# A change to a kernel

A Trainium2 kernel in raw Bass. Each change is traced through the code before it is run; then its result is given, and at the end why.

## The inputs

From the reference program:

~~~python
kernel_name = 'mk_xattn_ffn_d4_seqx_r4_8c924f'
~~~

The reference program's inputs, by name, type and shape:

~~~text
x: float32 [2, 1024, 256]
ctx_1024: float32 [2, 77, 256]
mask_BxS2_bf0: bool [2, 77]
mask_Bx1xSxS2_fk0: float32 [2, 1, 1024, 77]
L0_xattn_Wq: float32 [256, 256]
L0_xattn_bq: float32 [256]
L0_xattn_Wk: float32 [256, 256]
L0_xattn_bk: float32 [256]
L0_xattn_Wv: float32 [256, 256]
L0_xattn_bv: float32 [256]
L0_xattn_Wo: float32 [256, 256]
L0_xattn_bo: float32 [256]
L0_ffn_kernel: bfloat16 [256, 256]
L0_ffn_input_scale: float32 [1]
L0_ffn_kernel_scale: float32 [1]
L0_ffn_bias: bfloat16 [256]
L1_xattn_Wq: float32 [1024, 256]
L1_xattn_Wk: float32 [1024, 256]
L1_xattn_Wv: float32 [1024, 256]
L1_xattn_Wu: float32 [256, 1024]
L1_xattn_bu: float32 [256]
L1_xattn_qn_w: float32 [64]
L1_xattn_qn_b: float32 [64]
L1_xattn_kn_w: float32 [64]
L1_xattn_kn_b: float32 [64]
L1_ffn_router_w: float32 [8, 256]
L1_ffn_w1: float32 [8, 1024, 256]
L1_ffn_w2: float32 [8, 256, 1024]
L2_xattn_w1: float32 [256, 1024]
L2_xattn_b1: float32 [1024]
L2_xattn_w2: float32 [1024, 256]
L2_xattn_b2: float32 [256]
L2_xattn_g1: float32 [256]
L2_xattn_beta1: float32 [256]
L2_xattn_g2: float32 [256]
L2_xattn_beta2: float32 [256]
L2_xattn_g3: float32 [256]
L2_xattn_beta3: float32 [256]
L2_ffn_wg: float32 [256, 8]
L2_ffn_w1: float32 [8, 256, 512]
L2_ffn_w3: float32 [8, 256, 512]
L2_ffn_w2: float32 [8, 512, 256]
L3_xattn_Wq: float32 [256, 256]
L3_xattn_bq: float32 [256]
L3_xattn_Wk: float32 [256, 256]
L3_xattn_bk: float32 [256]
L3_xattn_Wv: float32 [256, 256]
L3_xattn_bv: float32 [256]
L3_xattn_Wo: float32 [256, 256]
L3_xattn_bo: float32 [256]
L3_ffn_clip_x: float32 [1]
L3_ffn_clip_down: float32 [1]
L3_ffn_w_gate: float32 [704, 256]
L3_ffn_w_up: float32 [704, 256]
L3_ffn_w_down: float32 [256, 704]
~~~

## The kernel

This version passes the check below. Parts that the changes do not touch are left out, as marked.

~~~python
from contextlib import ExitStack
import concourse.bass as bass
from concourse import mybir
F32 = mybir.dt.float32
F32R = mybir.dt.float32r
BF16 = mybir.dt.bfloat16
I32 = mybir.dt.int32
U8 = mybir.dt.uint8
ALU = mybir.AluOpType
ACT = mybir.ActivationFunctionType
AX = mybir.AxisListType
RMAX = bass.bass_isa.ReduceOp.max
P = 128
D = 256
KC = D // P
T = 2048
NT = T // P
B = 2
G = 4
GT = G * P
NG = NT // G
# ... lines 22 to 29 left out
E = 8
# ... lines 31 to 36 left out
QUARTER = P // 4
# ... lines 38 to 41 left out
        def sb(name, shape, dt=F32):
            return ctx.enter_context(nc.sbuf_tensor("ww_" + name, shape, dt))
        self.nc, self.i = nc, i
        sem = Semaphores(nc, ctx, "ww_")
# ... lines 46 to 99 left out
        def sb(name, shape, dt=F32):
            return ctx.enter_context(self.nc.sbuf_tensor("wk_" + name, shape, dt))
# ... lines 102 to 104 left out
        def sb(name, shape, dt=F32):
            return ctx.enter_context(self.nc.sbuf_tensor("wk_" + name, shape, dt))
# ... lines 107 to 114 left out
        self.ktmp, self.kvar, self.first = sb("ktmp", [H, CK]), sb("kvar", [H, CK]), sb("first", [1, P])
        self.ps = ctx.enter_context(self.nc.psum_tensor("wk_ps", [P, 2, BANK], F32))
# ... lines 117 to 212 left out
        for rows, fs in ((P, slice(0, FC - 1)), (LAST, slice(FC - 1, FC))):
            self.nc.scalar.copy(self.vw_hi[0:rows, b, fs, :], self.vw[0:rows, b, fs, :]).then_inc(ready, 1)
    def values_lo(self, b, lo, hi, ready):
        for rows, fs in ((P, slice(lo, min(hi, FC - 1))), (LAST, slice(FC - 1, FC))):
# ... lines 217 to 248 left out
    scale, width = WIDE ** -0.5, 2 * KEYS
    with ExitStack() as ctx:
        def sb(name, shape, dt=F32):
            return ctx.enter_context(nc.sbuf_tensor("L1_" + name, shape, dt))
        sem = Semaphores(nc, ctx, "L1_")
# ... lines 254 to 257 left out
        hT = spare[:, G * D:G * D + 2 * D].rearrange("p (n c t) -> p n c t", n=2, c=KC)
# ... lines 259 to 262 left out
        mv = small[:, P:P + 2 * NT].rearrange("p (t s) -> p t s", t=NT)
        qvar, qtmp, ssq = (small[:, (2 + m) * P:(2 + m) * P + 2 * H] for m in range(3))
        qrstd = small[:, 5 * P:5 * P + 4 * H].rearrange("p (n h) -> p n h", n=2)
        mx, den = (small[:, (6 + m) * P:(6 + m) * P + 3 * H].rearrange("p (n h) -> p n h", n=3) for m in range(2))
        pad, var, rstd, tmp = sb("pad", [P, 1]), sb("var", [P, NT]), sb("rstd", [P, NT]), sb("tmp", [P, NT])
# ... lines 268 to 274 left out
        ps = ctx.enter_context(nc.psum_tensor("L1_ps", [P, 8, BANK], F32))
        h_ready, h_later, hT_hi_ready, hT_lo_ready = sem("h_ready"), sem("h_later"), sem("hT_hi"), sem("hT_lo")
# ... lines 277 to 280 left out
        s_psum, s_taken, biased, max_ready, shifted = (sem("s_psum"), sem("s_taken"), sem("biased"), sem("max_ready"),
                                                       sem("shifted"))
# ... lines 283 to 654 left out
        self.scale, self.constants = 16 ** -0.5, constants
class Chain:
    def __init__(self, eng, sem, base=0, pad=None):
        self.eng, self.sem, self.base, self.pad, self.n = eng, sem, base, pad, 0
# ... lines 659 to 661 left out
    def wait(self):
        if not isinstance(self.base, int) or self.base + self.n:
            self.eng.wait_ge(self.sem, self.base + self.n)
# ... lines 665 to 667 left out
def spread(ap, axis, shape):
    return ap.unsqueeze(axis).broadcast_to(shape)
# ... lines 670 to 691 left out
    chain(nc.vector.scalar_tensor_tensor(out=t, in0=t, scalar=-0.703952253, in1=v, op0=ALU.mult, op1=ALU.mult))
    chain.wait()
    chain(nc.vector.scalar_tensor_tensor(out=r, in0=t, scalar=1.68191391, in1=r, op0=ALU.add, op1=ALU.mult))
# ... lines 695 to 697 left out
    chain(nc.vector.scalar_tensor_tensor(out=t, in0=t, scalar=CUBIC, in1=v, op0=ALU.mult, op1=ALU.mult))
    chain.wait()
    chain(nc.vector.scalar_tensor_tensor(out=t, in0=t, scalar=CUBIC * -10.0 / 3.0, in1=t, op0=ALU.add, op1=ALU.mult))
    chain.wait()
    chain(nc.vector.scalar_tensor_tensor(out=r, in0=t, scalar=1.875, in1=r, op0=ALU.add, op1=ALU.mult))
class Norm:
    STEPS = G + 3 + RSQRT_STEPS
    def __init__(self, nc, ctx, tag):
        def sb(name, shape):
            return ctx.enter_context(nc.sbuf_tensor(tag + name, shape, F32))
        self.nc = nc
        self.st, self.mv, self.pad = sb("st", [P, G, 6]), sb("mv", [P, G, 2]), sb("pad", [P, 1])
        self.var, self.rstd, self.tmp = sb("var", [P, G]), sb("rstd", [P, G]), sb("tmp", [P, G])
# ... lines 711 to 743 left out
def fp8_product(nc, k, i, keys):
    with ExitStack() as ctx:
        def sb(name, shape, dt=F32):
            return ctx.enter_context(nc.sbuf_tensor("f8_" + name, shape, dt))
        sem = Semaphores(nc, ctx, "f8_")
# ... lines 749 to 755 left out
        bias = sb("bias", [P, D], BF16)
        ident = sb("ident", [P, P], BF16)
        st, mv, pad = sb("st", [P, NT, 6]), sb("mv", [P, NT, 2]), sb("pad", [P, 1])
        var, rstd, tmp = sb("var", [P, NT]), sb("rstd", [P, NT]), sb("tmp", [P, NT])
# ... lines 760 to 768 left out
        loaded, weights_ready = sem("loaded"), sem("weights_ready")
# ... lines 770 to 849 left out
        def _(act):
            def scaled(g):
# ... lines 852 to 854 left out
                nc.scalar.activation(hf[:, g % 2], hb[:, g % 2].rearrange("p u d -> p (u d)"), ACT.Copy,
                                     scale=inverse[:, 0:1]).then_inc(hf_ready, 1)
# ... lines 857 to 861 left out
            def outputs(g):
                for half in range(2):
# ... lines 864 to 866 left out
                    nc.scalar.activation(y[:, g % 2, 2 * half:2 * half + 2, :], ps_y[:, half, :, 0:D], ACT.Copy,
                                         scale=product[:, 0:1]).then_inc(y_ready, 1)
# ... lines 869 to 924 left out
def route(nc, k, tag, hT, router, probs):
    with ExitStack() as ctx:
        def sb(name, shape, dt=F32):
            return ctx.enter_context(nc.sbuf_tensor(tag + name, shape, dt))
        sem = Semaphores(nc, ctx, tag)
        h = sb("rh", [P, NT, D])
        hg = sb("rhg", [P, KC, GT])
        rw = sb("rw", [P, KC, E])
        mx = sb("rmx", [P, NT])
        den = sb("rden", [P, NT])
        ps_t = ctx.enter_context(nc.psum_tensor(tag + "ps_rt", [P, KC, GT], F32))
        ps_l = ctx.enter_context(nc.psum_tensor(tag + "ps_rl", [P, NT * E], F32))
        norm = Norm(nc, ctx, tag + "r_")
        split = isinstance(hT, tuple)
        loaded, h_ready, hT_psum = sem("r_loaded"), sem("r_h_ready"), sem("r_hT_psum")
        hT_ready, hg_ready, hi_ready = sem("r_hT_ready"), sem("r_hg_ready"), sem("r_hi_ready")
        logits_group, logits_psum = sem("r_logits_group"), sem("r_logits_psum")
        max_ready, shifted, exp_ready, chain_sem = sem("r_max"), sem("r_shifted"), sem("r_exp"), sem("r_chain")
# ... lines 943 to 947 left out
        def _(dve):
# ... lines 949 to 959 left out
            logits = ps_l[:].rearrange("p (t e) -> p t e", e=E)
# ... lines 961 to 970 left out
        def _(act):
            with act.Fori(0, NG) as g:
                act.wait_ge(hT_psum, g + 1)
                nc.scalar.copy(hg[:], ps_t[:]).then_inc(hg_ready, 1)
                if split:
                    nc.scalar.copy(hT[0][:, :, bass.ts(g, GT)], ps_t[:]).then_inc(hi_ready, 1)
                else:
                    nc.scalar.copy(hT[:, :, bass.ts(g, GT)], ps_t[:]).then_inc(hT_ready, 1)
            act.wait_ge(shifted, 1)
            nc.scalar.activation(probs[:], probs[:], ACT.Exp).then_inc(exp_ready, 1)
        @block.tensor
        def _(pe):
            pe.wait_ge(loaded, 16)
            for g in range(NG):
                if g:
                    pe.wait_ge(hT_ready, g)
                for u in range(G):
                    pe.wait_ge(h_ready, g * G + u + 1)
# ... lines 989 to 991 left out
                ins.then_inc(hT_psum, 1)
# ... lines 993 to 998 left out
            ins.then_inc(logits_psum, 1)
# ... lines 1000 to 1004 left out
SLOTS = 2 * TILES
HEAD_FILL = 12
LOADS = 2
def top2_experts(nc, k, i):
    with ExitStack() as ctx:
        def sb(name, shape, dt=F32):
            return ctx.enter_context(nc.sbuf_tensor("t2_" + name, shape, dt))
        sem = Semaphores(nc, ctx, "t2_")
        rows = nc.dram_tensor("t2_rows", (ROWS, D), F32, kind="Internal").ap()
        total = nc.dram_tensor("t2_total", (ROWS, D), F32, kind="Internal").ap()
        ps = ctx.enter_context(nc.psum_tensor("t2_ps", [P, 8, BANK], F32))
        experts = sb("experts", [P, TILES], I32)
        index = sb("index", [P, SLOTS], I32)
# ... lines 1018 to 1043 left out
        with ExitStack() as early:
            dispatch_to_tiles(nc, k, i, early, sem, ps, rows, total, experts, index, slot_gate,
# ... lines 1046 to 1061 left out
        hT_psum, hT_hi_ready, hT_lo_ready = sem("hT_psum"), sem("hT_hi_ready"), sem("hT_lo_ready")
# ... lines 1063 to 1078 left out
        def _(pool):
            def gather(j):
                if j >= 3:
                    pool.wait_ge(hT_psum, j - 2)
# ... lines 1083 to 1099 left out
        def _(pe):
            def turn(j):
                pe.wait_ge(gathered[j % 3], 32 * (j // 3 + 1))
                if j >= 2:
                    pe.wait_ge(hT_lo_ready, j - 1)
                for u in range(2):
                    for kc in range(KC):
                        ins = nc.tensor.transpose(ps_t(j)[:, kc, u * P:(u + 1) * P], hg[:, j % 3, u, kc * P:(kc + 1) * P],
                                                  k.ident[:])
                ins.then_inc(hT_psum, 1)
# ... lines 1110 to 1147 left out
        def _(act):
            def rows_hi(j):
                act.wait_ge(hT_psum, j + 1)
                if j >= 2:
                    act.wait_ge(h_psum, (j - 1) * H2)
                nc.scalar.copy(hT_hi[:, j % 2], ps_t(j)).then_inc(hT_hi_ready, 1)
            def weights_hi(j):
# ... lines 1155 to 1157 left out
                nc.scalar.copy(w1_hi[:, j % 2], w1_in[:, j % 2]).then_inc(w1_hi_ready, 1)
# ... lines 1159 to 1161 left out
                nc.scalar.copy(w2_hi[:, j % 2], w2_in[:, j % 2]).then_inc(w2_hi_ready, 1)
# ... lines 1163 to 1178 left out
        def _(dve):
# ... lines 1180 to 1199 left out
            for j in range(TILES):
# ... lines 1201 to 1203 left out
                for q in range(H2):
                    dve.wait_ge(act_hi_ready, j * H2 + q + 1)
                    dve.wait_ge(whole_ready, j * H2 + q + 1)
                    nc.vector.tensor_tensor(act_lo[:, j % 2, 2 * q:2 * q + 2, :], whole[:, q % 2],
                                            act_hi[:, j % 2, 2 * q:2 * q + 2, :].bitcast(F32), ALU.subtract
# ... lines 1209 to 1217 left out
def dispatch_to_tiles(nc, k, i, ctx, sem, ps, rows, total, experts, index, slot_gate, experts_ready, index_ready,
                      rows_stored, load_weights, gather_rows):
    def sb(name, shape, dt=F32):
# ... lines 1221 to 1228 stand in the diff
    mv = sb("mv", [P, NT, 2])
    var, rstd, tmp, pad = sb("var", [P, NT]), sb("rstd", [P, NT]), sb("tmp", [P, NT]), sb("pad", [P, 1])
    empty = sb("empty", [P, 2, D])
    before8, before, ones = sb("before8", [P, E, E]), sb("before", [P, P]), sb("ones", [P, P], BF16)
    before_b = sb("before_b", [P, P], BF16)
    equal, others, second = sb("equal", [P, NT, E]), sb("others", [P, NT, E]), sb("second", [P, NT, E])
    earlier = sb("earlier", [P, E])
# ... lines 1236 to 1239 left out
    tiles, first, last = sb("tiles", [P, E]), sb("first", [P, E]), sb("last", [P, E])
    tri, past, expert = sb("tri", [P, E, E]), sb("past", [P, TILES, E]), sb("expert", [P, TILES])
    slot = sb("slot", [P, NT, E])
    pair, both = sb("pair", [P, 2, NT]), sb("both", [P, NT])
# ... lines 1244 to 1249 left out
    loaded, h_ready, hT_psum, hT_ready = sem("d_loaded"), sem("d_h_ready"), sem("d_hT_psum"), sem("d_hT_ready")
    logits_psum, shifted, exp_ready = sem("d_logits"), sem("d_shifted"), sem("d_exp")
    iota_ready, cleared = sem("d_iota"), sem("d_cleared")
    picked_ready, order_psum = sem("d_picked"), sem("d_order")
    lane_ready, value_ready, slots_psum = sem("d_lane"), sem("d_value"), sem("d_slots")
# ... lines 1255 to 1273 stand in the diff
                load_weights(sp, j)
# ... lines 1275 to 1280 stand in the diff
                           ).then_inc(iota_ready, 1)
            nc.gpsimd.iota(earlier[:], [[-1, E]], base=E, channel_multiplier=0, allow_small_or_imprecise_dtypes=True
# ... lines 1283 to 1291 left out
            pool.wait_ge(rows_stored, 64)
            pool.wait_ge(index_ready, 1)
# ... lines 1294 to 1353 stand in the diff
            for d in range(1, NT + 1):
                ins = nc.tensor.matmul(ps_o[:, d * E:(NT + 1) * E], ones[:], picked[:, 0:(NT + 1 - d) * E],
# ... lines 1356 to 1365 left out
        @block.vector
        def _(dve):
# ... lines 1368 to 1386 stand in the diff
            chain(nc.vector.reciprocal(den[:], den[:]))
            chain.wait()
            chain(nc.vector.tensor_tensor(probs[:], probs[:], spread(den[:], 2, wide), ALU.mult))
            chain.wait()
            dve.wait_ge(iota_ready, 6)
            def best(values, mine):
                order = spread(earlier[:], 1, wide)
                chain(nc.vector.tensor_reduce(mx[:], values[:], AX.X, ALU.max))
                chain.wait()
                chain(nc.vector.tensor_tensor(equal[:], values[:], spread(mx[:], 2, wide), ALU.is_equal))
# ... lines 1397 to 1399 left out
                chain(nc.vector.tensor_reduce(mx[:], equal[:], AX.X, ALU.max))
                chain.wait()
                chain(nc.vector.tensor_tensor(mine[:], spread(mx[:], 2, wide), order, ALU.is_equal))
                chain.wait()
            best(probs, sel)
            chain(nc.vector.scalar_tensor_tensor(out=others[:], in0=sel[:], scalar=-4.0, in1=probs[:],
# ... lines 1406 to 1487 left out
def transformer_block(nc, k, i):
    scale = float(D) ** -0.5
    with ExitStack() as ctx:
        def sb(name, shape, dt=F32):
            return ctx.enter_context(nc.sbuf_tensor("tb_" + name, shape, dt))
        sem = Semaphores(nc, ctx, "tb_")
# ... lines 1494 to 1496 left out
        ctx_rows, after = sb("ctx_rows", [KEYS, B, D]), sb("after", [P, P])
# ... lines 1498 to 1505 left out
        st, mv, pad = sb("st", [P, 2 * DUO, 6]), sb("mv", [P, 2 * DUO, 2]), sb("pad", [P, 1])
        var, tmp = sb("var", [P, 2 * DUO]), sb("tmp", [P, 2 * DUO])
        rstd, shift = sb("rstd", [P, 4, 2, 2 * DUO]), sb("shift", [P, 4, 2, 2 * DUO])
        mx, cmx = sb("mx", [P, DUO]), sb("cmx", [P, DUO])
        nmx, cnmx = sb("nmx", [P, DUO]), sb("cnmx", [P, DUO])
        den, cden, rden = sb("den", [P, 2, DUO]), sb("cden", [P, 2, DUO]), sb("rden", [P, 2, DUO])
        ps = ctx.enter_context(nc.psum_tensor("tb_ps", [P, 8, BANK], F32))
# ... lines 1513 to 1702 left out
        def _(act):
            def normalised(m, n, q, source, out, slot):
                act.wait_ge(moments_ready[m], n)
                for u in range(DUO):
                    nc.scalar.activation(out(u), source(u), ACT.Identity, bias=shift[:, m, n % 2, slot + u:slot + u + 1],
                                         scale=rstd[:, m, n % 2, slot + u:slot + u + 1]).then_inc(rows_ready[m], 1)
# ... lines 1709 to 1730 left out
            def turned_rows(name, q, out, ready, m):
                act.wait_ge(turned_loaded, 4 * KC * 16)
                act.wait_ge(turn_psum, turn_at[name, q] + 1)
                for kc in range(KC):
                    nc.scalar.activation(out[:, kc, :], in_halves(turn_bank(name, q))[:, kc, :], ACT.Identity,
                                         bias=turned[:, m + 1, kc:kc + 1], scale=turned[:, m, kc:kc + 1]).then_inc(ready, 1)
# ... lines 1737 to 1754 left out
            def context_taken(c):
                act.wait_ge(turn_psum, turn_at["cs", c] + 1)
                nc.scalar.copy(cs[:].rearrange("p u n -> p (u n)"), turn_bank("cs", c)[:, 0:DUO * KEYS]).then_inc(turn_taken, 1)
# ... lines 1758 to 1762 left out
            def context_turned(c):
# ... lines 1764 to 1766 left out
                nc.scalar.copy(pcT[:].rearrange("n u t -> n (u t)"), turn_bank("cT", c)[0:KEYS, 0:DUO * P]).then_inc(turn_taken, 1)
# ... lines 1768 to 1845 left out
        def _(dve):
# ... lines 1847 to 1870 left out
            def maxima(a):
                t0 = unit(a)[1]
                dve.wait_ge(after_loaded, 16)
                for u in range(DUO):
# ... lines 1875 to 1882 left out
                    nc.vector.tensor_scalar(nmx[:, u:u + 1], mx[:, u:u + 1], -scale, None, ALU.mult).then_inc(s_max, 1)
            def context_maxima(c):
# ... lines 1885 to 1887 left out
                nc.vector.tensor_scalar(cnmx[:], cmx[:], -scale, None, ALU.mult).then_inc(c_max, 1)
# ... lines 1889 to 1955 left out
CSLOTS = CAPACITY // P
MARKS = 5
TURNS = 2
class ChoiceMarks:
# ... lines 1960 to 1988 left out
    def lanes(self, act, part):
        es = slice(self.CUT[part], self.CUT[part + 1])
        act.wait_ge(self.here_ready, part + 1)
        self.nc.scalar.activation(self.place[:, :, es, 4, :], self.here[:, :, es, :], ACT.Copy, scale=self.lane_no[:, 0:1]
# ... lines 1993 to 1997 left out
def choose_tokens(nc, k, i, ctx, sem, ps, rows, total, lo, place, index, score, value_ready, choice_stored, marks_of,
                  first_loads):
    def sb(name, shape, dt=F32):
# ... lines 2001 to 2008 stand in the diff
    mv = sb("mv", [P, NT, 2])
    var, rstd, tmp, pad = sb("var", [P, NT]), sb("rstd", [P, NT]), sb("tmp", [P, NT]), sb("pad", [P, 1])
    ones, before = sb("ones", [P, P]), sb("before", [P, P])
# ... lines 2012 to 2019 left out
    same, same_b, more = sb("same", [P, TE]), sb("same_b", [P, TE], BF16), sb("more", [P, TE])
    rank, picked = sb("rank", [P, NT, E]), sb("picked", [P, TE], BF16)
    at, hi_i, lo_i = sb("at", [P, TE], I32), sb("hi_i", [P, TE], I32), sb("lo_i", [P, TE], I32)
    beyond, rest, filler = sb("beyond", [P, TE]), sb("rest", [P, TE]), sb("filler", [P, BANK], BF16)
    hi, s0, s1, s2 = marks_of.hi, marks_of.s0, marks_of.s1, marks_of.s2
    loaded, h_ready, hT_psum, hT_ready = sem("c_loaded"), sem("c_h_ready"), sem("c_hT_psum"), sem("c_hT_ready")
    logits_psum, shifted, exp_ready = sem("c_logits"), sem("c_shifted"), sem("c_exp")
    count_ready, total_ready, marks_ready, ranks_psum = sem("c_count"), sem("c_total"), sem("c_marks"), sem("c_ranks")
    probs_ready, turned_psum, thr_ready, limit_psum = sem("c_probs"), sem("c_turned"), sem("c_thr"), sem("c_limit")
# ... lines 2029 to 2108 stand in the diff
                keep_busy(nc, ps[:, 7, :], filler, 5)
                pe.wait_ge(count_ready, VALUES * (step + 1))
                nc.tensor.matmul(ps_c[:, 0:WAYS], own[:], counts[:, step % 2, :], start=True, stop=True
                                 ).then_inc(total_ready, 1)
            pe.wait_ge(thr_ready, 1)
            nc.tensor.transpose(ps_m, thr_wide[:], k.ident[:]).then_inc(limit_psum, 1)
            def earlier(out, marks, done):
                nc.tensor.matmul(out, before_b[:], marks[:], start=True, stop=False)
                for d in range(1, NT):
                    ins = nc.tensor.matmul(out[:, d * E:TE], ones_b[:], marks[:, 0:TE - d * E],
# ... lines 2119 to 2121 left out
            nc.tensor.matmul(ps_c[:, 0:E], ones[:], count[:], start=True, stop=True)
            earlier(ps_r, same_b, ranks_psum)
            pe.wait_ge(picked_ready, 1)
            earlier(ps_o, picked, order_psum)
        @block.vector
# ... lines 2127 to 2133 stand in the diff
            chain(nc.vector.tensor_copy(before_b[:], before[:]))
            chain(nc.vector.memset(ones[:], 1.0))
            chain(nc.vector.memset(ones_b[:], 1.0))
# ... lines 2137 to 2140 left out
            low = 1 << (2 * BIT_PAIRS - 2)
            for v in range(WAYS):
                chain(nc.vector.memset(cand[:, 0, v:v + 1].bitcast(I32), v * low))
# ... lines 2144 to 2155 stand in the diff
            chain(nc.vector.reciprocal(den[:], den[:]))
            chain.wait()
            nc.vector.tensor_tensor(probs[:], probs[:], spread(den[:], 2, wide), ALU.mult).then_inc(probs_ready, 1)
# ... lines 2159 to 2161 left out
            for step in range(BIT_PAIRS):
# ... lines 2163 to 2174 left out
                if last_step:
                    chain(nc.vector.scalar_tensor_tensor(out=passed[:, 0, :], in0=ps_c[:, 0:WAYS], scalar=float(CAPACITY),
# ... lines 2177 to 2229 left out
def choice_experts(nc, k, i, down):
    with ExitStack() as ctx:
        def sb(name, shape, dt=F32):
            return ctx.enter_context(nc.sbuf_tensor("ch_" + name, shape, dt))
        sem = Semaphores(nc, ctx, "ch_")
        rows = nc.dram_tensor("ch_rows", (T, D), F32, kind="Internal").ap()
        total = nc.dram_tensor("ch_total", (T, D), F32, kind="Internal").ap()
        k.choice_total = total
        ps = ctx.enter_context(nc.psum_tensor("ch_ps", [P, 8, BANK], F32))
        lo = sb("lo", [P, E, NT])
        place = sb("place", [P, NT, E, MARKS, CSLOTS], BF16)
        index, score = sb("index", [P, E, CSLOTS], I32), sb("score", [P, E, CSLOTS])
# ... lines 2242 to 2252 left out
        with ExitStack() as early:
            choose_tokens(nc, k, i, early, sem, ps, rows, total, lo, place, index, score, value_ready, choice_stored,
# ... lines 2255 to 2277 left out
        routed_ready, hT_psum, hT_hi_ready, hT_lo_ready = sem("routed"), sem("hT_psum"), sem("hT_hi"), sem("hT_lo")
# ... lines 2279 to 2281 left out
        chain_sem = sem("chain")
# ... lines 2283 to 2292 left out
        def _(pool):
            def at(s, u):
                return bass.IndirectOffsetOnAxis(ap=index[:, s // TURNS, s % TURNS * G + u:s % TURNS * G + u + 1], axis=0)
            def gather(s):
                pool.wait_ge(index_ready, s // TURNS + 1)
                if s >= 3:
                    pool.wait_ge(hT_psum, s - 2)
# ... lines 2300 to 2324 left out
        def _(pe):
# ... lines 2326 to 2334 left out
            def turn(s):
                pe.wait_ge(routed_ready, s + 1)
                pe.wait_ge(index_ready, min((s + TURNS - 1) // TURNS + 1, E))
                if s:
                    pe.wait_ge(hT_lo_ready, s)
                for u in range(G):
                    for kc in range(KC):
                        ins = nc.tensor.transpose(ps_t(kc)[:, u * P:(u + 1) * P], hg[:, s % 3, u, kc * P:(kc + 1) * P],
                                                  k.ident[:])
                ins.then_inc(hT_psum, 1)
# ... lines 2345 to 2392 left out
        def _(act):
            def weight_hi(e, m):
# ... lines 2395 to 2400 left out
                nc.scalar.copy(w_hi[e % 2][m][:], w_in[m][:]).then_inc(w_hi_ready[m], 1)
            def rows_hi(s):
                act.wait_ge(hT_psum, s + 1)
                if s >= 2:
                    act.wait_ge(gu_psum, (s - 1) * CHC)
                nc.scalar.copy(hT_hi[:, s % 2], ps[:, 0:2, :]).then_inc(hT_hi_ready, 1)
            def hid_round(q):
# ... lines 2408 to 2410 left out
                nc.scalar.copy(hid_hi[:, q // CHC % 2, q % CHC, :], hid[:, q % 2, :]).then_inc(hid_hi_ready, 1)
# ... lines 2412 to 2524 left out
IC = -(-IH // P)
# ... lines 2526 to 2530 left out
class DownWeights:
# ... lines 2532 to 2534 left out
    def allocate(self, ctx):
        nc = self.nc
        def sb(name, shape, dt=F32):
            return ctx.enter_context(nc.sbuf_tensor("qw_" + name, shape, dt))
        sem = Semaphores(nc, ctx, "qw_")
# ... lines 2540 to 2542 left out
        self.loaded, self.down_loaded, self.cleared = sem("loaded"), sem("down_loaded"), sem("cleared")
        self.w_inv_ready, self.w_rounded, self.w_clipped = sem("w_inv"), sem("w_rounded"), sem("w_clipped")
        self.chain_sem, self.ready = sem("chain"), sem("ready")
    def begin(self, ctx):
        def sb(name, shape, dt=F32):
            return ctx.enter_context(self.nc.sbuf_tensor("qw_" + name, shape, dt))
# ... lines 2549 to 2617 left out
def int8_feed_forward(nc, k, i, out, down):
    with ExitStack() as ctx:
        def sb(name, shape, dt=F32):
            return ctx.enter_context(nc.sbuf_tensor("q8_" + name, shape, dt))
        sem = Semaphores(nc, ctx, "q8_")
# ... lines 2623 to 2625 left out
        wdT, ident = sb("wdT", [P, IC, D], BF16), sb("ident", [P, P], BF16)
        mv, pad = sb("mv", [P, NT, 2]), sb("pad", [P, 1])
        var, rstd, tmp, shift = sb("var", [P, NT]), sb("rstd", [P, NT]), sb("tmp", [P, NT]), sb("shift", [P, NT])
# ... lines 2629 to 2634 left out
        ps = ctx.enter_context(nc.psum_tensor("q8_ps", [P, 4, BANK], F32))
# ... lines 2636 to 2645 left out
        chain_sem, scale_ready = sem("chain"), sem("scale_ready")
# ... lines 2647 to 2695 left out
            def turn(j):
                if j >= 2:
                    pe.wait_ge(turn_taken, j - 1)
                for src, rows, at, cols in turns[j][1]:
                    ins = nc.tensor.transpose(ps_w[0:rows, j % 2, at:at + cols], src, ident[0:cols, 0:cols])
                ins.then_inc(turn_psum, 1)
# ... lines 2702 to 2891 left out
        ins = nc.vector.bn_aggr(mv[:, t, :], st[:, t, :])
# ... lines 2893 to 2899 left out
def narrow_attention(nc, k, a, source):
    hd = 16
    with ExitStack() as ctx:
        def sb(name, shape, dt=F32):
            return ctx.enter_context(nc.sbuf_tensor(a.tag + name, shape, dt))
        sem = Semaphores(nc, ctx, a.tag)
# ... lines 2906 to 2912 left out
        first = a.beside is not None
# ... lines 2914 to 2916 left out
        st, mv, pad = sb("st", [P, NT, 6]), sb("mv", [P, NT, 2]), sb("pad", [P, 1])
        var, rstd, tmp = sb("var", [P, NT]), sb("rstd", [P, NT]), sb("tmp", [P, NT])
        h, hT = sb("h", [P, NT, D]), sb("hT", [P, 2, KC, GT])
        qT = sb("qT", [P, HC16, T])
        s, mx = sb("s", [P, G, H, KEYS]), sb("mx", [P, G, H])
# ... lines 2922 to 2927 left out
        ps = ctx.enter_context(nc.psum_tensor(a.tag + "ps", [P, 8, BANK], F32))
# ... lines 2929 to 2936 left out
        h_ready, hT_psum, hT_ready = sem("h_ready"), sem("hT_psum"), sem("hT_ready")
        q_psum, q_ready, bo_added = sem("q_psum"), sem("q_ready"), sem("bo_added")
        s_psum, s_taken, max_ready, shifted, exp_ready = (sem("s_psum"), sem("s_taken"), sem("max_ready"),
                                                          sem("shifted"), sem("exp_ready"))
# ... lines 2941 to 3316 left out
        def sb(name, shape, dt=F32):
            return ctx.enter_context(nc.sbuf_tensor(name, shape, dt))
        k.x = sb("x", [P, NT, D])
        k.ident = sb("ident", [P, P])
# ... lines 3321 to 3338 left out
        wide = WideWeights(nc, early, i)
# ... lines 3340 to 3409 left out
~~~

## The check

Each version is built for the chip and then run in the instruction-level simulator with its race detector on. The run must end, and the outputs must be finite and agree with the reference within bounds. A version can fail by a data race, a semaphore race, a deadlock, NaN or inf, wrong values, a read of memory that it has not written, or a refusal by the build. The simulator fills memory that was never written with NaN and refuses most reads of bytes that still belong to an earlier tile. The race detector takes semaphore waits and drains, with what follows from them, as order. Queue order serves between TensorE's matmuls and transposes, except in the row-tile case below; on another engine it does not order a compute instruction's write after an earlier compute instruction's read, whatever the distance. It also counts as data races, when nothing orders them, two engines on one PSUM bank and 32-partition quadrant, reads included; two matmuls from different row tiles of one tiling mode into one bank and quadrant; and two Pool instructions in which different Q7 cores both read or both write the same 16 partitions, the cores being counted from each operand's start partition. A wait on an engine's compute instruction covers its earlier compute instructions. Most reads of SBUF or PSUM bytes last written under another tensor's name are refused, padding included.

## Change 1, to the kernel above

~~~diff
--- before.py
+++ after.py
@@ -1221,8 +1221,13 @@
         return ctx.enter_context(nc.sbuf_tensor("t2d_" + name, shape, dt))
     PAIRS = 2 * NT
     h = sb("h", [P, NT, D])
-    hT = sb("hT", [P, 2, KC, GT])
-    rw, of_expert = sb("rw", [P, KC, E]), sb("of_expert", [E, 2, GT])
+    hT = sb("hT", [P, NG, KC, GT])
+    rw, of_expert = sb("rw", [P, KC, QUARTER]), sb("of_expert", [P, GT])
+    shift = sb("shift", [P, NT])
+    by_act = (1, 4, 6)
+    by_dve = [t for t in range(NT) if t not in by_act]
+    shift_ready, h_act, rw_cleared = sem("d_shift"), sem("d_h_act"), sem("d_rw_cleared")
+    hT_rest, expert_rest = sem("d_hT_rest"), sem("d_expert_rest")
     expert_psum, expert_rows = sem("d_expert_psum"), sem("d_expert_rows")
     probs = sb("probs", [P, NT, E])
     mx, den = sb("mx", [P, NT]), sb("den", [P, NT])
@@ -1255,19 +1260,25 @@
     chain_sem, filler_ready = sem("d_chain"), sem("d_filler")
     PARTS = 4
     with nc.Block() as block:
-        ps_l = ps[:, 4, 0:NT * E]
+        ps_l = ps[:, 4, :]
+        strips = ps[:, 5, :]
+        def turn_banks(g):
+            first = (0, 2, 6, 0)[g]
+            return ps[:, first:first + 2, :]
         ps_o = ps[:, 5, 0:(NT + 1) * E]
         ps_i = ps[:, 6, 0:2 * SLOTS]
         @block.sync
         def _(sp):
-            sp.dma_start(rw[:], i["L1_ffn_routerT"].rearrange("(c p) e -> p c e", p=P)).then_inc(loaded, 16)
             sp.dma_start(before8[:], i["before8"]).then_inc(loaded, 16)
             sp.dma_start(before[:], i["before128"]).then_inc(loaded, 16)
+            sp.wait_ge(rw_cleared, 1)
+            sp.dma_start(rw[:, :, 0:E], i["L1_ffn_routerT"].rearrange("(c p) e -> p c e", p=P)).then_inc(loaded, 16)
             sp.dma_start(total[0:T, :].rearrange("(t p) d -> p t d", p=P), k.x[:]).then_inc(rows_stored, 16)
             sp.wait_ge(cleared, 1)
             for dst in (rows, total):
                 sp.dma_start(dst[T:ROWS, :].rearrange("(t p) d -> p t d", p=P), empty[:]).then_inc(rows_stored, 16)
-            sp.wait_ge(h_ready, NT)
+            sp.wait_ge(h_ready, len(by_dve))
+            sp.wait_ge(h_act, len(by_act))
             sp.dma_start(rows[0:T, :].rearrange("(t p) d -> p t d", p=P), h[:]).then_inc(rows_stored, 16)
             sp.wait_ge(experts_ready, 1)
             for j in range(2):
@@ -1275,6 +1286,7 @@
             sp.wait_ge(rows_stored, 64)
         @block.gpsimd
         def _(pool):
+            nc.gpsimd.memset(rw[:], 0.0).then_inc(rw_cleared, 1)
             nc.gpsimd.memset(filler[:], 1.0).then_inc(filler_ready, 1)
             nc.gpsimd.memset(empty[:], 0.0).then_inc(cleared, 1)
             nc.gpsimd.iota(lanes[:], [[1, P]], base=0, channel_multiplier=0, allow_small_or_imprecise_dtypes=True
@@ -1294,60 +1306,59 @@
             gather_rows(0)
         @block.scalar
         def _(act):
-            def logits_copied(g):
-                act.wait_ge(expert_psum, g + 1)
-                if g >= 2:
-                    act.wait_ge(logits_psum, g - 1)
-                nc.scalar.copy(of_expert[:, g % 2, :], ps[0:E, 5 + g % 2, :]).then_inc(expert_rows, 1)
+            act.wait_ge(shift_ready, 1)
+            for t in by_act:
+                nc.scalar.activation(h[:, t, :], k.x[:, t, :], ACT.Identity, bias=shift[:, t:t + 1],
+                                     scale=rstd[:, t:t + 1]).then_inc(h_act, 1)
             for g in range(NG):
                 act.wait_ge(hT_psum, g + 1)
-                if g >= 2:
-                    act.wait_ge(expert_psum, g - 1)
-                nc.scalar.copy(hT[:, g % 2], ps[:, 2 * (g % 2):2 * (g % 2) + 2, :]).then_inc(hT_ready, 1)
-                if g:
-                    logits_copied(g - 1)
-            logits_copied(NG - 1)
+                if g < NG - 1:
+                    nc.scalar.copy(hT[:, g], turn_banks(g)).then_inc(hT_ready, 1)
+                else:
+                    nc.scalar.copy(hT[:, g, 0, :], turn_banks(g)[:, 0, :]).then_inc(hT_ready, 1)
+            act.wait_ge(expert_psum, NG // 2)
+            nc.scalar.copy(of_expert[:, 0:GT // 2], strips[:, 0:GT // 2]).then_inc(expert_rows, 1)
             act.wait_ge(shifted, 1)
             nc.scalar.activation(probs[:], probs[:], ACT.Exp).then_inc(exp_ready, 1)
         @block.tensor
         def _(pe):
             def turn(g):
-                if g >= 2:
-                    pe.wait_ge(hT_ready, g - 1)
+                if g == NG - 1:
+                    pe.wait_ge(hT_ready, 1)
                 for u in range(G):
                     t = g * G + u
-                    pe.wait_ge(h_ready, t + 1)
+                    if t in by_act:
+                        pe.wait_ge(h_act, by_act.index(t) + 1)
+                    else:
+                        pe.wait_ge(h_ready, by_dve.index(t) + 1)
                     for kc in range(KC):
-                        ins = nc.tensor.transpose(ps[:, 2 * (g % 2) + kc, u * P:(u + 1) * P],
-                                                  h[:, t, kc * P:(kc + 1) * P], k.ident[:])
+                        ins = nc.tensor.transpose(turn_banks(g)[:, kc, u * P:(u + 1) * P], h[:, t, kc * P:(kc + 1) * P],
+                                                  k.ident[:])
                 ins.then_inc(hT_psum, 1)
+            def by_expert(gs):
+                pe.wait_ge(hT_ready, gs[-1] + 1)
+                if gs[-1] == NG - 1:
+                    pe.wait_ge(hT_rest, 1)
+                for kc in range(KC):
+                    for g in gs:
+                        rows = slice(g * QUARTER, (g + 1) * QUARTER)
+                        ins = nc.tensor.matmul(strips[rows, :], rw[:, kc, :], hT[:, g, kc, :], start=(kc == 0),
+                                               stop=(kc == KC - 1), tile_position=(0, rows.start))
+                ins.then_inc(expert_psum, 1)
             pe.wait_ge(filler_ready, 1)
             keep_busy(nc, ps[:, 7, :], filler, HEAD_FILL)
-            turn(0)
-            turn(1)
+            for g in range(NG):
+                turn(g)
             pe.wait_ge(loaded, 48)
-            def by_expert(g):
-                pe.wait_ge(hT_ready, g + 1)
-                if g >= 2:
-                    pe.wait_ge(expert_rows, g - 1)
-                for kc in range(KC):
-                    ins = nc.tensor.matmul(ps[0:E, 5 + g % 2, :], rw[:, kc, :], hT[:, g % 2, kc, :],
-                                           start=(kc == 0), stop=(kc == KC - 1))
-                ins.then_inc(expert_psum, 1)
-            def by_token(g):
-                pe.wait_ge(expert_rows, g + 1)
-                for u in range(G):
-                    t = g * G + u
-                    ins = nc.tensor.transpose(ps_l[:, t * E:(t + 1) * E], of_expert[:, g % 2, u * P:(u + 1) * P],
-                                              k.ident[0:E, 0:E])
-                ins.then_inc(logits_psum, 1)
-            for g in range(NG):
-                by_expert(g)
-                if g + 2 < NG:
-                    turn(g + 2)
-                if g:
-                    by_token(g - 1)
-            by_token(NG - 1)
+            for first in range(0, NG, 2):
+                by_expert((first, first + 1))
+            for u in range(G):
+                if u == 0:
+                    pe.wait_ge(expert_rows, 1)
+                if u == G // 2:
+                    pe.wait_ge(expert_rest, 1)
+                ins = nc.tensor.transpose(ps_l[:, u * P:(u + 1) * P], of_expert[:, u * P:(u + 1) * P], k.ident[:])
+            ins.then_inc(logits_psum, 1)
             keep_busy(nc, ps[:, 7, :], filler, 28)
             pe.wait_ge(picked_ready, 1)
             nc.tensor.matmul(ps_o, before_b[:], picked[:], start=True, stop=False)
@@ -1368,19 +1379,27 @@
             chain = Chain(dve, chain_sem, 0, pad[:])
             row_moments(nc, chain, range(NT), k.st, mv, var, rstd, tmp)
             chain.wait()
-            for t in range(NT):
+            nc.vector.scalar_tensor_tensor(out=shift[:], in0=mv[:, :, 0], scalar=-1.0, in1=rstd[:], op0=ALU.mult,
+                                           op1=ALU.mult).then_inc(shift_ready, 1)
+            for t in by_dve:
                 nc.vector.tensor_scalar(h[:, t, :], k.x[:, t, :], mv[:, t, 0:1], rstd[:, t:t + 1],
                                         ALU.subtract, ALU.mult).then_inc(h_ready, 1)
             dve.wait_ge(loaded, 48)
             chain(nc.vector.tensor_copy(before_b[:], before[:]))
             chain(nc.vector.memset(ones[:], 1.0))
             chain(nc.vector.memset(picked[:, NT * E:(NT + 1) * E], 0.0))
-            dve.wait_ge(logits_psum, NG)
-            logits = ps_l.rearrange("p (t e) -> p t e", e=E)
+            dve.wait_ge(hT_psum, NG)
+            nc.vector.tensor_copy(hT[:, NG - 1, 1, :], turn_banks(NG - 1)[:, 1, :]).then_inc(hT_rest, 1)
+            dve.wait_ge(expert_psum, NG // 2)
+            nc.vector.tensor_copy(of_expert[:, GT // 2:GT], strips[:, GT // 2:GT]).then_inc(expert_rest, 1)
+            dve.wait_ge(logits_psum, 1)
+            logits = ps_l.rearrange("p (u g e) -> p g u e", u=G, g=NG)[:, :, :, 0:E]
             wide = [P, NT, E]
-            chain(nc.vector.tensor_reduce(mx[:], logits, AX.X, ALU.max))
-            chain.wait()
-            nc.vector.tensor_tensor(probs[:], logits, spread(mx[:], 2, wide), ALU.subtract).then_inc(shifted, 1)
+            own_max = mx[:].rearrange("p (g u) -> p g u", u=G)
+            chain(nc.vector.tensor_reduce(own_max, logits, AX.X, ALU.max))
+            chain.wait()
+            nc.vector.tensor_tensor(probs[:].rearrange("p (g u) e -> p g u e", u=G), logits,
+                                    spread(own_max, 3, [P, NG, G, E]), ALU.subtract).then_inc(shifted, 1)
             dve.wait_ge(exp_ready, 1)
             chain(nc.vector.tensor_reduce(den[:], probs[:], AX.X, ALU.add))
             chain.wait()
@@ -2001,8 +2020,13 @@
         return ctx.enter_context(nc.sbuf_tensor("ct_" + name, shape, dt))
     TE = NT * E
     h = sb("h", [P, NT, D])
-    hT = sb("hT", [P, 2, KC, GT])
-    rw, of_expert = sb("rw", [P, KC, E]), sb("of_expert", [E, 2, GT])
+    hT = sb("hT", [P, NG, KC, GT])
+    rw, of_expert = sb("rw", [P, KC, QUARTER]), sb("of_expert", [P, GT])
+    shift = sb("shift", [P, NT])
+    by_act = (1, 4, 6)
+    by_dve = [t for t in range(NT) if t not in by_act]
+    shift_ready, h_act, rw_cleared = sem("c_shift"), sem("c_h_act"), sem("c_rw_cleared")
+    hT_rest, expert_rest = sem("c_hT_rest"), sem("c_expert_rest")
     expert_psum, expert_rows = sem("c_expert_psum"), sem("c_expert_rows")
     probs = sb("probs", [P, NT, E])
     mx, den = sb("mx", [P, NT]), sb("den", [P, NT])
@@ -2029,80 +2053,85 @@
     picked_ready, order_psum, iota_ready = sem("c_picked"), sem("c_order"), sem("c_iota")
     chain_sem, filler_ready = sem("c_chain"), sem("c_filler")
     with nc.Block() as block:
-        ps_l, ps_c, ps_r, ps_o = ps[:, 4, 0:TE], ps[:, 5, 0:E], ps[:, 6, 0:TE], ps[:, 7, 0:TE]
+        strips = ps[:, 5, :]
+        def turn_banks(g):
+            first = (0, 2, 6, 0)[g]
+            return ps[:, first:first + 2, :]
+        ps_l, ps_c, ps_r, ps_o = ps[:, 4, :], ps[:, 5, 0:E], ps[:, 6, 0:TE], ps[:, 7, 0:TE]
         ps_p, ps_m = ps[:, 0, 0:P], ps[:, 1, 0:P]
         @block.sync
         def _(sp):
-            sp.dma_start(rw[:], i["L2_ffn_wg"].rearrange("(c p) e -> p c e", p=P)).then_inc(loaded, 16)
             sp.dma_start(before[:], i["before128"]).then_inc(loaded, 16)
+            sp.wait_ge(rw_cleared, 1)
+            sp.dma_start(rw[:, :, 0:E], i["L2_ffn_wg"].rearrange("(c p) e -> p c e", p=P)).then_inc(loaded, 16)
             sp.dma_start(total.rearrange("(t p) d -> p t d", p=P), k.x[:]).then_inc(choice_stored, 16)
             first_loads(sp)
-            sp.wait_ge(h_ready, NT)
+            sp.wait_ge(h_ready, len(by_dve))
+            sp.wait_ge(h_act, len(by_act))
             sp.dma_start(rows.rearrange("(t p) d -> p t d", p=P), h[:]).then_inc(choice_stored, 16)
             sp.wait_ge(choice_stored, 32)
         @block.gpsimd
         def _(pool):
+            nc.gpsimd.memset(rw[:], 0.0).then_inc(rw_cleared, 1)
             nc.gpsimd.memset(filler[:], 1.0).then_inc(filler_ready, 1)
             nc.gpsimd.iota(apart[:], [[E - 1, P]], base=0, channel_multiplier=1, allow_small_or_imprecise_dtypes=True
                            ).then_inc(iota_ready, 1)
             marks_of.iotas(iota_ready)
         @block.scalar
         def _(act):
-            def logits_copied(g):
-                act.wait_ge(expert_psum, g + 1)
-                if g >= 2:
-                    act.wait_ge(logits_psum, g - 1)
-                nc.scalar.copy(of_expert[:, g % 2, :], ps[0:E, 6 + g % 2, :]).then_inc(expert_rows, 1)
+            act.wait_ge(shift_ready, 1)
+            for t in by_act:
+                nc.scalar.activation(h[:, t, :], k.x[:, t, :], ACT.Identity, bias=shift[:, t:t + 1],
+                                     scale=rstd[:, t:t + 1]).then_inc(h_act, 1)
             for g in range(NG):
                 act.wait_ge(hT_psum, g + 1)
-                if g >= 2:
-                    act.wait_ge(expert_psum, g - 1)
-                nc.scalar.copy(hT[:, g % 2], ps[:, 2 * (g % 2):2 * (g % 2) + 2, :]).then_inc(hT_ready, 1)
-                if g:
-                    logits_copied(g - 1)
-            logits_copied(NG - 1)
+                if g < NG - 1:
+                    nc.scalar.copy(hT[:, g], turn_banks(g)).then_inc(hT_ready, 1)
+                else:
+                    nc.scalar.copy(hT[:, g, 0, :], turn_banks(g)[:, 0, :]).then_inc(hT_ready, 1)
+            act.wait_ge(expert_psum, NG // 2)
+            nc.scalar.copy(of_expert[:, 0:GT // 2], strips[:, 0:GT // 2]).then_inc(expert_rows, 1)
             act.wait_ge(shifted, 1)
             nc.scalar.activation(probs[:], probs[:], ACT.Exp).then_inc(exp_ready, 1)
         @block.tensor
         def _(pe):
             def turn(g):
-                if g >= 2:
-                    pe.wait_ge(hT_ready, g - 1)
+                if g == NG - 1:
+                    pe.wait_ge(hT_ready, 1)
                 for u in range(G):
                     t = g * G + u
-                    pe.wait_ge(h_ready, t + 1)
+                    if t in by_act:
+                        pe.wait_ge(h_act, by_act.index(t) + 1)
+                    else:
+                        pe.wait_ge(h_ready, by_dve.index(t) + 1)
                     for kc in range(KC):
-                        ins = nc.tensor.transpose(ps[:, 2 * (g % 2) + kc, u * P:(u + 1) * P],
-                                                  h[:, t, kc * P:(kc + 1) * P], k.ident[:])
+                        ins = nc.tensor.transpose(turn_banks(g)[:, kc, u * P:(u + 1) * P], h[:, t, kc * P:(kc + 1) * P],
+                                                  k.ident[:])
                 ins.then_inc(hT_psum, 1)
+            def by_expert(gs):
+                pe.wait_ge(hT_ready, gs[-1] + 1)
+                if gs[-1] == NG - 1:
+                    pe.wait_ge(hT_rest, 1)
+                for kc in range(KC):
+                    for g in gs:
+                        rows = slice(g * QUARTER, (g + 1) * QUARTER)
+                        ins = nc.tensor.matmul(strips[rows, :], rw[:, kc, :], hT[:, g, kc, :], start=(kc == 0),
+                                               stop=(kc == KC - 1), tile_position=(0, rows.start))
+                ins.then_inc(expert_psum, 1)
             pe.wait_ge(filler_ready, 1)
             keep_busy(nc, ps[:, 7, :], filler, HEAD_FILL)
-            turn(0)
-            turn(1)
+            for g in range(NG):
+                turn(g)
             pe.wait_ge(loaded, 32)
-            def by_expert(g):
-                pe.wait_ge(hT_ready, g + 1)
-                if g >= 2:
-                    pe.wait_ge(expert_rows, g - 1)
-                for kc in range(KC):
-                    ins = nc.tensor.matmul(ps[0:E, 6 + g % 2, :], rw[:, kc, :], hT[:, g % 2, kc, :],
-                                           start=(kc == 0), stop=(kc == KC - 1))
-                ins.then_inc(expert_psum, 1)
-            def by_token(g):
-                pe.wait_ge(expert_rows, g + 1)
-                for u in range(G):
-                    t = g * G + u
-                    ins = nc.tensor.transpose(ps_l[:, t * E:(t + 1) * E], of_expert[:, g % 2, u * P:(u + 1) * P],
-                                              k.ident[0:E, 0:E])
-                ins.then_inc(logits_psum, 1)
-            for g in range(NG):
-                by_expert(g)
-                if g + 2 < NG:
-                    turn(g + 2)
-                if g:
-                    by_token(g - 1)
-            by_token(NG - 1)
-            pe.wait_ge(hT_ready, NG)
+            for first in range(0, NG, 2):
+                by_expert((first, first + 1))
+            for u in range(G):
+                if u == 0:
+                    pe.wait_ge(expert_rows, 1)
+                if u == G // 2:
+                    pe.wait_ge(expert_rest, 1)
+                ins = nc.tensor.transpose(ps_l[:, u * P:(u + 1) * P], of_expert[:, u * P:(u + 1) * P], k.ident[:])
+            ins.then_inc(logits_psum, 1)
             pe.wait_ge(probs_ready, 1)
             nc.tensor.transpose(ps_p, probs[:].rearrange("p t e -> p (t e)"), k.ident[:]).then_inc(turned_psum, 1)
             for step in range(BIT_PAIRS):
@@ -2127,7 +2156,9 @@
         def _(dve):
             chain = Chain(dve, chain_sem, 0, pad[:])
             row_moments(nc, chain, range(NT), k.st, mv, var, rstd, tmp)
-            for t in range(NT):
+            nc.vector.scalar_tensor_tensor(out=shift[:], in0=mv[:, :, 0], scalar=-1.0, in1=rstd[:], op0=ALU.mult,
+                                           op1=ALU.mult).then_inc(shift_ready, 1)
+            for t in by_dve:
                 nc.vector.tensor_scalar(h[:, t, :], k.x[:, t, :], mv[:, t, 0:1], rstd[:, t:t + 1],
                                         ALU.subtract, ALU.mult).then_inc(h_ready, 1)
             dve.wait_ge(loaded, 32)
@@ -2144,12 +2175,18 @@
                 chain(nc.vector.memset(pair[:, v:v + 1], v * (low >> 2)))
             for n in range(2):
                 chain(nc.vector.memset(counts[:, n, 0:1], float(P)))
-            dve.wait_ge(logits_psum, NG)
-            logits = ps_l.rearrange("p (t e) -> p t e", e=E)
+            dve.wait_ge(hT_psum, NG)
+            nc.vector.tensor_copy(hT[:, NG - 1, 1, :], turn_banks(NG - 1)[:, 1, :]).then_inc(hT_rest, 1)
+            dve.wait_ge(expert_psum, NG // 2)
+            nc.vector.tensor_copy(of_expert[:, GT // 2:GT], strips[:, GT // 2:GT]).then_inc(expert_rest, 1)
+            dve.wait_ge(logits_psum, 1)
+            logits = ps_l.rearrange("p (u g e) -> p g u e", u=G, g=NG)[:, :, :, 0:E]
             wide = [P, NT, E]
-            chain(nc.vector.tensor_reduce(mx[:], logits, AX.X, ALU.max))
-            chain.wait()
-            nc.vector.tensor_tensor(probs[:], logits, spread(mx[:], 2, wide), ALU.subtract).then_inc(shifted, 1)
+            own_max = mx[:].rearrange("p (g u) -> p g u", u=G)
+            chain(nc.vector.tensor_reduce(own_max, logits, AX.X, ALU.max))
+            chain.wait()
+            nc.vector.tensor_tensor(probs[:].rearrange("p (g u) e -> p g u e", u=G), logits,
+                                    spread(own_max, 3, [P, NG, G, E]), ALU.subtract).then_inc(shifted, 1)
             dve.wait_ge(exp_ready, 1)
             chain(nc.vector.tensor_reduce(den[:], probs[:], AX.X, ALU.add))
             chain.wait()
~~~

### Trace

**1. Inventory of the diff.**
- `dispatch_to_tiles` buffers: `hT` becomes `[P, NG, KC, GT]`, `rw` becomes `[P, KC, 32]`, `of_expert` becomes `[P, GT]`. `shift`, `by_act = (1, 4, 6)`, `by_dve` (13 tiles) and five semaphores are new.
- Banks: `ps_l` is bank 4 whole, `strips` is bank 5, and `turn_banks(g)` starts at banks 0, 2, 6, 0.
- Sync queue: the `rw` load waits for `rw_cleared`, and the store of `h` waits for `h_ready` 13 and `h_act` 3.
- Pool: a memset of `rw` is added first.
- Scalar: three normalised tiles, four copies into `hT` (the last one bank only), then half of `strips`.
- Tensor: four turns, two `by_expert` pairs in column tiles, and four transposes into bank 4.
- Vector: `shift`, thirteen tiles, the other bank of turn 3, the other half of `strips`, then maxima and subtraction on a re-viewed `logits`.
- `choose_tokens`: the same edits with `c_` semaphores and `loaded` 32.

**2. Is `rw` whole before its first read?** Pool runs `memset(rw[:], 0.0)` and increments `rw_cleared`. The DMA waits for 1 and then writes `rw[:, :, 0:E]`. TensorE waits for `loaded` 48, which is three loads at 16 each and the full sum, so the `rw` load and the memset behind it are both done. In the second function the two loads give 32. Columns 8 to 31 are zeros, so the unused strip rows are finite.

**3. Do ScalarE's tiles have their operands?** `shift = -mean * rstd` increments `shift_ready`, and ScalarE waits for 1. The activation computes `rstd * x + shift`, which equals `(x - mean) * rstd`. `rstd` was written by earlier Vector instructions, and a wait on that engine's later instruction covers them. In `choose_tokens` no `chain.wait()` is printed between `row_moments` and the `shift` instruction. The end of `row_moments` is left out. The replaced first instruction read `mv` and `rstd` at the same point, so the new one asks for no fresher bytes, and the question rests on the unseen end alone.

**4. Semaphore indices for `h`.** t=0 waits for `h_ready` 1; t=1 for `h_act` 1; t=4 for `h_act` 2; t=6 for `h_act` 3; t=7 is `by_dve.index(7)` = 4, so `h_ready` 5; t=15 waits for `h_ready` 13. The totals are 13 and 3, which are also what the store of `h` waits for.

**5. Turns and their banks.** Turn 0 writes banks 0 and 1, turn 1 writes 2 and 3, and turn 2 writes 6 and 7. Bank 7 was last written by `keep_busy`, also on TensorE. Turn 3 reuses 0 and 1 after `hT_ready` 1, which is ScalarE's copy of turn 0. ScalarE then reads bank 0 of turn 3 while Vector reads bank 1, each after `hT_psum` 4. Those two concurrent reads are in different banks, so they do not meet. ScalarE may still be reading banks 2, 3, 6 or 7, none of them Vector's.

**6. The expert products.** The first pair waits for `hT_ready` 2, the second for `hT_ready` 4 and `hT_rest` 1. For g=0 the output is partitions 0 to 31 of bank 5, for g=1 32 to 63, for g=3 96 to 127, each with `tile_position=(0, 32g)` matching its start partition. M is 32, K is 128, N is 512 fp32, one bank. The start flags are per bank and quadrant, as the Trainium skill's PSUM page states, so interleaving g=0 and g=1 between kc=0 and kc=1 clears no other group's bits. All the products use the same row group, so different row tiles do not arise.

**7. Who reads `strips`, and in what order?** ScalarE:
`act.wait_ge(expert_psum, NG // 2)`
`nc.scalar.copy(of_expert[:, 0:GT // 2], strips[:, 0:GT // 2]).then_inc(expert_rows, 1)`
Vector:
`dve.wait_ge(expert_psum, NG // 2)`
`nc.vector.tensor_copy(of_expert[:, GT // 2:GT], strips[:, GT // 2:GT]).then_inc(expert_rest, 1)`
`NG // 2` is 2, and both waits pass on the second pair's increment. Each copy spans all 128 partitions of bank 5: ScalarE bytes 0 to 1023 of every partition, Vector bytes 1024 to 2047. `strips = ps[:, 5, :]` is one bank, so both are in every quadrant of bank 5.

**8. Does anything order the two copies?** ScalarE's last waits before its copy are `hT_psum` 4 and `expert_psum` 2. Vector's are `hT_psum` 4 and `expert_psum` 2. Only TensorE waits for `expert_rows` and `expert_rest`; Vector waits for no ScalarE increment between `expert_psum` and its copy, and ScalarE's next wait, `shifted`, comes after its own copy. `hT_rest` reaches ScalarE through `expert_psum` 2, but it lies before Vector's second copy. The order is open in both directions. The Trainium skill's PSUM page says that ScalarE and VectorE reads of one bank and quadrant collide even at disjoint columns, and the check counts reads. Disjoint column halves do not close the suspicion: this is a bank conflict.

**9. The same in `choose_tokens`.** `strips` is again bank 5, and the same two waits and copies stand there. The conflict occurs a second time.

**10. After the copies.** The transpose for u=0 waits for `expert_rows` 1, and u=2 for `expert_rest` 1. Row 32g+e of `of_expert` goes to column u\*128+32g+e of bank 4. The view `(u g e) -> p g u e` with e=32 cut to 8 yields token tile g\*4+u, matching `mx` and `probs` as `(g u)`. Vector reads three free dimensions with one PSUM input per instruction, which is legal, and `logits_psum` 1 follows the last transpose.

**11. Later use of the banks.** `ps_o` or `ps_c` in bank 5 follows TensorE's waits for both copies. `keep_busy` on bank 7 follows `hT_ready` 4. In `choose_tokens`, `ps_p` in bank 0 and `ps_m` in bank 1 follow `hT_ready` 4 and `hT_rest`, so the removed `pe.wait_ge(hT_ready, NG)` is already covered.

**12. Space and cycles.** Per function `hT` grows 8192 bytes, `of_expert` shrinks 2048, `rw` grows 192 and `shift` adds 64: 6400 bytes per partition. The total cannot be formed from the printed lines. No wait cycle shows: `shift`, tiles, turns, `hT_ready`/`hT_rest`, products, copies and transposes run forward only.

**13. Weighing.** Values, initialisation and progress trace clean. The unordered pair of reads on bank 5 follows from printed lines and is present on every schedule, in both functions. A refusal for space is the only possible earlier failure, and no line supports it. The forecast is a data race of the bank-conflict kind, between ScalarE's and Vector's copies out of `strips`.

Verdict before the run: it fails with a data race (chance of passing: 5 in 100).

### Result

The version failed with a data race.

~~~text
PsumBankConflict: PSUM bank conflict (core 0): Activation READ(t2_ps) and the earlier DVE READ(t2_ps) both use PSUM bank 5, partitions 0-31, and nothing orders them: the earlier instruction is DVE instruction #666 and engine Activation is only synchronized with DVE instructions through #665.
Prior Instruction I-5376 : DVE TensorCopy wait:S[t2_d_expert_psum]>=2 out=[dt.float32@t2d_of_expert_set+256:[[512, 128], [1, 256]]] in=[dt.float32@t2_ps_set+2816:[[4096, 128], [1, 256]]]  update:S[t2_d_expert_rest]++1
Current Instruction I-5102 : ACT TensorCopy wait:S[t2_d_expert_psum]>=2 out=[dt.float32@t2d_of_expert_set:[[512, 128], [1, 256]]] in=[dt.float32@t2_ps_set+2560:[[4096, 128], [1, 256]]]  update:S[t2_d_expert_rows]++1
~~~

## Trying a fix

Steps 7 to 9 found this: Activation's I-5102 and DVE's I-5376 read bank 5 unordered; Activation is synchronized only through DVE #665, not #666. In both functions Vector needs `expert_rows` 1; splitting by quadrants would instead hold the first transpose for both copies.

~~~diff
--- before.py
+++ after.py
@@ -1391,5 +1391,5 @@
             dve.wait_ge(hT_psum, NG)
             nc.vector.tensor_copy(hT[:, NG - 1, 1, :], turn_banks(NG - 1)[:, 1, :]).then_inc(hT_rest, 1)
-            dve.wait_ge(expert_psum, NG // 2)
+            dve.wait_ge(expert_rows, 1)
             nc.vector.tensor_copy(of_expert[:, GT // 2:GT], strips[:, GT // 2:GT]).then_inc(expert_rest, 1)
             dve.wait_ge(logits_psum, 1)
@@ -2178,5 +2178,5 @@
             dve.wait_ge(hT_psum, NG)
             nc.vector.tensor_copy(hT[:, NG - 1, 1, :], turn_banks(NG - 1)[:, 1, :]).then_inc(hT_rest, 1)
-            dve.wait_ge(expert_psum, NG // 2)
+            dve.wait_ge(expert_rows, 1)
             nc.vector.tensor_copy(of_expert[:, GT // 2:GT], strips[:, GT // 2:GT]).then_inc(expert_rest, 1)
             dve.wait_ge(logits_psum, 1)
~~~

ScalarE increments `expert_rows` only after its copy, which itself waits for `expert_psum` 2, so Vector's copy follows both the products and ScalarE's read. `hT_rest` still precedes the new wait, so no cycle forms. The count is 1 and no space is added. The remaining risk is a fault in `choose_tokens` that the first one hid, such as the unseen end of `row_moments`; it weighs little. Chance of passing: 85 in 100.

The patched version passed the check.

The pass confirms that the check finds no data race with both hunks in. Neither hunk was tested alone, and the patched version was not run on a chip. This is a cure: Vector's copy now follows ScalarE's, and the half-and-half drain stays. It gives up only the overlap of those two copies. "Vector needs `expert_rows` 1" is too strong: ScalarE waiting for `expert_rest` before its copy would order the pair too. The failing run reported nothing after ScalarE's copy, so the remaining risk lay in the rest of `dispatch_to_tiles` too, not in `choose_tokens` alone. The printed code shows no third place to mend.

## Why change 1 failed

The deciding rule is the check's: two engines on one bank and quadrant conflict when nothing orders them, reads included. Before the change only ScalarE copied the expert rows, and Vector read bank 4 after `logits_psum`.

The skill's page "PSUM — Partial Sum Buffer" reports that such overlapping reads raise the error and mostly return wrong data. On a chip, the two copies are exposed to that whenever they overlap in time.

The trace in hindsight. The forecast was right, and by the reported cause. Steps 7 and 8 decided it, and both hold. The arithmetic of step 12 recounts to 8192 - 2048 + 192 + 64 = 6400 bytes.

The failing run did not report step 9's second pair, in `choose_tokens`, as it stopped in `t2_ps`; the patched version orders that pair too. Step 3 rested on the unseen end of `row_moments`, and step 12 could not form the space total. The failing version reached the simulator, so space is settled. Step 13 was too strong in calling a refusal for space the only possible earlier failure: each function also adds five semaphores, and no total of these is printed either. The patched version keeps the `shift` instruction and passed, which settles step 3's doubt for this check only.

To carry over. When one PSUM drain is split between ScalarE and Vector, check that the halves lie in different banks or 32-partition quadrants, or that semaphore waits put one copy after the other; disjoint columns of one bank are not enough, even for two reads.
